# A change to a kernel

A Trainium2 kernel in raw Bass. Each change is traced through the code before it is run; then its result is given, and at the end why.

## The inputs

From the reference program:

~~~python
kernel_name = 'mk_seq_preln_d1_jaxref_r8_788ef5'
~~~

The reference program's inputs, by name, type and shape:

~~~text
L0_attn_x: float32 [16, 256, 256]
L0_attn_wq: float32 [256, 256]
L0_attn_wk: float32 [256, 256]
L0_attn_wv: float32 [256, 256]
L0_attn_wo: float32 [256, 256]
L0_ffn_gate_cp: float32 [2033]
L0_ffn_up_cp: float32 [2033]
L0_ffn_down_cp: float32 [2033]
~~~

## The kernel

This version passes the check below.

~~~python
from contextlib import ExitStack
import numpy as np
import concourse.bass as bass
from concourse import mybir
F32 = mybir.dt.float32
F32R = mybir.dt.float32r
BF16 = mybir.dt.bfloat16
ALU = mybir.AluOpType
ACT = mybir.ActivationFunctionType
AX = mybir.AxisListType
B, S, D = 16, 256, 256
H, DH = 16, 16
INTER = 1024
WINDOW = 32
AHEAD = WINDOW // 2
EPS = 1e-5
SCALE = DH ** -0.5
NEG = -1e30
SEQS = 2
T = SEQS * S
TURNS = B // SEQS
TT = T // 128
KB = D // 128
IB = INTER // 128
NP = H // 2
NG = H // 4
J1 = 128 - AHEAD
W1 = S - J1
W0 = 128 + AHEAD
SW = S + W1
STACK = 64
HP = NP // 2
DMA = 16
COMPRESSION = 128.9
NW = INTER * D
NC = max(16, int(NW / COMPRESSION))
NQ = NW // 128
TAPS, POWERS = 5, 4
CHUNKS = 3 * NQ // 512
def spline_grid():
    step = (NC - 1.0) / (NW - 1.0)
    first = np.clip(np.floor(np.arange(NQ) * 128 * step).astype(np.int64), 0, NC - 2)
    psi = np.arange(NQ) * 128 * step - first - 1.0
    return step, first, psi
STEP, FIRST, PSI = spline_grid()
COLUMNS = (np.arange(NQ).reshape(INTER, KB).T.reshape(-1), np.arange(NQ).reshape(D, IB).T.reshape(-1))
COLUMNS = (COLUMNS[0], COLUMNS[0], COLUMNS[1])
def spline_tables():
    p = np.arange(128) * STEP
    smooth = 0.5 * np.array([[0, 0, 2, 0, 0], [0, -1, 0, 1, 0], [-1, 4, -5, 2, 0], [-1, 3, -3, 1, 0]], np.float64)
    jump = 0.5 * np.array([[1, -2, 0, 2, -1], [1, -4, 6, -4, 1]], np.float64)
    binomial = ((1, 0, 0, 0), (1, 1, 0, 0), (1, 2, 1, 0), (1, 3, 3, 1))
    rows = np.zeros((3, 32, 2, 128), np.float64)
    for r in range(TAPS):
        for j in range(POWERS):
            for part, table in ((0, jump), (1, smooth)):
                for k in range(j, len(table)):
                    rows[:, r * POWERS + j, part] += table[k, r] * binomial[k][j] * p ** (k - j)
    rows[2] *= 0.5
    powers = np.zeros((3, 32, NQ), np.float64)
    for m in range(3):
        for j in range(POWERS):
            powers[m, j:TAPS * POWERS:POWERS] = PSI[COLUMNS[m]] ** j
    over = np.maximum(PSI[None, :] + p[:, None], 0.0) ** 2
    return (rows.reshape(96, -1).astype(np.float32), powers.reshape(96, -1).astype(np.float32),
            over.astype(np.float32))
PERIOD = 62.0
def steps_of_turn():
    table = [("x", 0, 1, -70.2, 0), ("la", 0, 2, -62.2, 3.4), ("lb", 0, 2, -57.5, 2.25),
             ("zt", 0, 2, -53.5, 0.19), ("qk", 0, 4, -45.4, 3.0), ("ld", 0, 2, -40.2, 3.16),
             ("s1", 0, 8, -25.9, 2.48), ("ld", 2, 2, -8.5, 6.19), ("mt", 0, 2, -7.3, 30.57),
             ("v", 0, 2, -3.4, 2.97), ("sc", 0, 8, -0.4, 3.31), ("s1", 8, 8, 5.8, 2.39),
             ("av", 0, 4, 7.4, 7.44), ("sc", 8, 8, 30.0, 3.93), ("ot", 0, 2, 32.4, 0.59),
             ("xr", 0, 2, 37.9, 11.59), ("on", 0, 2, 38.0, 31.28), ("av", 4, 4, 39.2, 7.25),
             ("wo", 0, 2, 41.3, 30.92), ("ma", 0, 2, 41.8, 32.5), ("mb", 0, 2, 44.1, 31.5),
             ("ot", 2, 2, 67.2, 0.21), ("z2", 0, 2, 75.6, 3.69), ("ga", 0, 8, 82.2, 3.68),
             ("up", 0, 8, 84.8, 3.83), ("ic", 0, 8, 87.6, 3.47), ("dn", 0, 8, 121.5, 2.9),
             ("y", 0, 2, 133.2, 8.72)]
    return [(what, n + i, at + gap * i) for what, n, count, at, gap in table for i in range(count)]
def all_steps():
    out = [(t * PERIOD + at, what, t, n) for t in range(TURNS) for what, n, at in steps_of_turn()]
    out += [(-70, "raw", 0, 0), (-51, "split", 0, 0), (-47, "tap", 0, 0)]
    out += [((-33, -30.5, -28)[u] if u < 3 else -27 + 6.5 * (u - 2), "ws", 0, u) for u in range(CHUNKS)]
    return [i[1:] for i in sorted(out, key=lambda i: i[0])]
STEPS = all_steps()
def count_steps():
    seen, out = {}, {}
    for what, t, n in STEPS:
        seen[what] = seen.get(what, 0) + 1
        out[what, t, n] = seen[what]
    return out
COUNT = count_steps()
def nth(what, t, n):
    return COUNT[what, t, n] if t >= 0 else 0
RING = ("zt", "qk", "v", "mt", "av", "ot", "on", "wo", "z2", "ga", "up", "dn")
PAIRS = ("s1", "sc", "ws")
def places(kinds, banks):
    at = {i: k for k, i in enumerate(STEPS)}
    free, had, bank, before = [-1] * banks, [None] * banks, {}, {}
    for k, (what, t, n) in enumerate(STEPS):
        if what in kinds and not (what == "dn" and n % 4):
            b = min(range(banks), key=lambda i: free[i])
            assert free[b] < k, (what, t, n)
            bank[what, t, n], before[what, t, n] = b, had[b]
            had[b] = what, t, n
            free[b] = at["y", t, n // 4] if what == "dn" else k
    return bank, before
RING_BANK, RING_BEFORE = places(RING, 4)
PAIR_BANK, PAIR_BEFORE = places(PAIRS, 2)
BEFORE = {**RING_BEFORE, **PAIR_BEFORE}
def build(nc, x, wqk, wv, wo, points, powers, rows, over, ident, identb, upper, out):
    ctx = ExitStack()
    with ctx:
        def sb(name, shape, dt=F32):
            return ctx.enter_context(nc.sbuf_tensor(name, shape, dt))
        def sem(name):
            return ctx.enter_context(nc.semaphore(name))
        ID = sb("ID", [128, 128])
        IDB = sb("IDB", [128, 128], BF16)
        UP = sb("UP", [128, 256], BF16)
        WQKh = sb("WQKh", [128, KB, 2 * D], F32R)
        WQKl = sb("WQKl", [128, KB, 2 * D], F32R)
        WV = sb("WV", [128, KB, 2 * D], F32R)
        WO = sb("WO", [128, KB, 2 * D], F32R)
        WGUh = sb("WGUh", [128, 2, KB, INTER], F32R)
        WGUl = sb("WGUl", [128, 2, KB, INTER], F32R)
        WD = sb("WD", [128, IB, 2 * D], F32R)
        X = sb("X", [128, TT, D])
        X1 = [sb(f"X1{i}", [128, TT, D]) for i in range(2)]
        Z = sb("Z", [128, TT, D])
        ST, MV, VE, RSTD = ([sb(f"{n}{i}", [128, TT] + w) for i in range(2)]
                            for n, w in (("ST", [6]), ("MV", [2]), ("VE", []), ("RSTD", [])))
        HALF = sb("HALF", [128, SEQS])
        ZT = sb("ZT", [128, 2, KB, T], F32R)
        YT = sb("YT", [128, 2, KB, T], F32R)
        OTT = sb("OTT", [128, 2, KB, S], F32R)
        QM = sb("QM", [128, SEQS, NP, S], F32R)
        KS = sb("KS", [128, SEQS, NP, S], F32R)
        QKS = [sb(f"QKS{i}", [128, 2, T], F32R) for i in range(3)]
        V = sb("V", [128, TT, H, 2, DH])
        M = sb("M", [128, SEQS, 2, H])
        P = sb("P", [128, 2, 4, SW])
        OT = sb("OT", [128, NG, S])
        R = sb("R", [128, TT, H])
        MT = sb("MT", [H, S], F32R)
        STAGED = [X[:, :, :].rearrange("p j d -> p (j d)").rearrange("p (a t) -> p a t", a=2).bitcast(F32R)] + [
            q[:, :, :] for q in QKS]
        RAW = P[:, :, :, :].rearrange("p a b c -> p (a b c)")
        with ExitStack() as early:
            TAP = early.enter_context(nc.sbuf_tensor("TAP", [96, NQ], F32))
            POWER = early.enter_context(nc.sbuf_tensor("POWER", [96, NQ], F32))
            OVER = early.enter_context(nc.sbuf_tensor("OVER", [128, NQ], F32))
            W = early.enter_context(nc.sbuf_tensor("W", [128, 4, 512], F32))
            ROWS = early.enter_context(nc.sbuf_tensor("ROWS", [96, 2, 128], F32))
        IN = sb("IN", [128, IB, 2, T], F32R)
        GU = sb("GU", [128, 2, T])
        ring = [ctx.enter_context(nc.psum_tensor(f"ring{i}", [128, 512], F32)) for i in range(4)]
        pairs = [ctx.enter_context(nc.psum_tensor(f"pair{i}", [128, 2, 512], F32)) for i in range(2)]
        ident_loaded, mask_loaded, raw_loaded, points_loaded, x_loaded = map(sem, (
            "ident_loaded", "mask_loaded", "raw_loaded", "points_loaded", "x_loaded"))
        qk_loaded = [[sem(f"qk_loaded{s}{h}") for h in range(2)] for s in range(SEQS)]
        m_loaded = [sem(f"m_loaded{s}") for s in range(SEQS)]
        xr_loaded, y_stored = ([[sem(f"{n}{i}{s}") for s in range(SEQS)] for i in range(2)]
                               for n in ("xr_loaded", "y_stored"))
        filled, raw_high, raw_low, tapped, ws_over, ws_sum, ws_high, ws_low = map(sem, (
            "filled", "raw_high", "raw_low", "tapped", "ws_over", "ws_sum", "ws_high", "ws_low"))
        zt_made, qk_made, v_made, s1_made, mt_made, sc_made, av_made, ot_made, on_made, wo_made, z2_made = map(sem, (
            "zt_made", "qk_made", "v_made", "s1_made", "mt_made", "sc_made", "av_made", "ot_made", "on_made",
            "wo_made", "z2_made"))
        ga_made, up_made, dn_made, ws_made = map(sem, ("ga_made", "up_made", "dn_made", "ws_made"))
        zt_high, qk_high, v_done, exp_done, av_done, on_high, z2_high, tanh_done, in_high = map(sem, (
            "zt_high", "qk_high", "v_done", "exp_done", "av_done", "on_high", "z2_high", "tanh_done", "in_high"))
        zt_low, qk_low, max_done, mt_done, recip_done, ot_done, on_low, wo_done, z2_low, ga_done, up_done, y_done = map(
            sem, ("zt_low", "qk_low", "max_done", "mt_done", "recip_done", "ot_done", "on_low", "wo_done", "z2_low",
                  "ga_done", "up_done", "y_done"))
        stats_done, mean_done, var_done, rstd_done, norm_done = ([sem(f"{n}{i}") for i in range(2)] for n in (
            "stats_done", "mean_done", "var_done", "rstd_done", "norm_done"))
        sel_done, in_low = map(sem, ("sel_done", "in_low"))
        N_QK, N_M = 6 * DMA, 2 * DMA
        def emptied(step):
            what, t, n = step
            if what == "dn":
                return y_done, nth("y", t, n // 4)
            done = {"zt": zt_low, "qk": qk_low, "v": v_done, "mt": mt_done, "av": av_done, "ot": ot_done, "on": on_low,
                    "wo": wo_done, "z2": z2_low, "ga": ga_done, "up": up_done, "s1": max_done, "sc": exp_done,
                    "ws": ws_sum}[what]
            return done, nth(*step)
        def bank(what, t, n):
            return ring[RING_BANK[what, t, n - n % 4 if what == "dn" else n]]
        def pair(what, t, n):
            return pairs[PAIR_BANK[what, t, n]]
        def halves(bk):
            return bk[:].rearrange("p (k t) -> p k t", k=2)
        def seq(buf, part, s):
            return buf[:, part, :, s * S:(s + 1) * S]
        def raw(i, n):
            return RAW[:, i * KB * D:(i + n) * KB * D].rearrange("p (k c) -> p k c", k=KB)
        def spline_part(u, part):
            m, j = divmod(u, 4)
            if m < 2:
                return (WGUh, WGUl)[part][:, m, j // 2, j % 2 * 512:(j % 2 + 1) * 512]
            return WD[:, 2 * j:2 * j + 2, part * D:(part + 1) * D]
        def spline_over(u):
            m, j = divmod(u, 4)
            if m < 2:
                return OVER[:].rearrange("p (o k) -> p k o", k=KB)[:, j // 2, j % 2 * 512:(j % 2 + 1) * 512]
            return OVER[:].rearrange("p (h i) -> p i h", i=IB)[:, 2 * j:2 * j + 2, :]
        def shaped(ap, u):
            return ap if u < 8 else ap.rearrange("p (a n) -> p a n", a=2)
        block = ctx.enter_context(nc.Block())
        @block.sync
        def _(sp):
            def tokens(dram, t, s, n):
                a = t * T + s * S
                return dram[a:a + n, :].rearrange("(j p) d -> p j d", p=128)
            for what, t, n in STEPS:
                if what == "raw":
                    sp.dma_start(X[:], tokens(x, 0, 0, T)).then_inc(x_loaded, DMA)
                    sp.dma_start(ID[:], ident).then_inc(ident_loaded, DMA)
                    sp.dma_start(raw(0, 2), wqk.rearrange("(k p) c -> p k c", p=128)).then_inc(raw_loaded, DMA)
                    sp.dma_start(raw(2, 1), wv.rearrange("(k p) c -> p k c", p=128)).then_inc(raw_loaded, DMA)
                    sp.dma_start(raw(3, 1), wo.rearrange("(k p) c -> p k c", p=128)).then_inc(raw_loaded, DMA)
                    for dst, src in ((IDB, identb), (UP, upper)):
                        sp.dma_start(dst[:], src).then_inc(mask_loaded, DMA)
                    for dst, src in ((TAP, points), (POWER, powers), (OVER, over)):
                        sp.dma_start(dst[:], src).then_inc(points_loaded, DMA)
                    sp.dma_start(ROWS[:], rows.rearrange("r (a p) -> r a p", a=2)).then_inc(points_loaded, DMA)
                elif what == "x" and t:
                    if t:
                        sp.wait_ge(zt_made, nth("zt", t - 1, 1))
                    if t:
                        sp.wait_ge(qk_loaded[0][0], N_QK * t)
                    if t:
                        sp.wait_ge(qk_loaded[1][0], N_QK * t)
                    sp.dma_start(X[:], tokens(x, t, 0, T)).then_inc(x_loaded, DMA)
                elif what == "ld":
                    q, h = divmod(n, 2)
                    sp.wait_ge(filled, 4)
                    if t:
                        sp.wait_ge(sc_made, nth("sc", t - 1, q * NP + h * HP + HP - 1))
                    for w in range(2):
                        sp.wait_ge(qk_low, nth("qk", t, 2 * h + w))
                        hi, lo = (STAGED[2 * h + w][:, part, q * S:(q + 1) * S].bitcast(F32) for part in range(2))
                        dst, parts = ((QM, (hi, lo, hi)), (KS, (hi, hi, lo)))[w]
                        for k, src in enumerate(parts):
                            sp.dma_start(dst[k:128:4, q, h * HP:(h + 1) * HP, :].bitcast(F32), src).then_inc(
                                qk_loaded[q][h], DMA)
                elif what == "mt":
                    sp.wait_ge(mt_done, nth("mt", t, n))
                    for a in range(2):
                        r = STACK * a + STACK - 1
                        sp.dma_start(QM[r:r + 1, n, :, :].bitcast(F32),
                                     MT[a * NP:(a + 1) * NP, :].bitcast(F32)).then_inc(m_loaded[n], DMA)
                elif what == "xr":
                    if t >= 2:
                        sp.wait_ge(y_stored[t % 2][n], DMA * (t // 2))
                    sp.dma_start(X1[t % 2][:, 2 * n:2 * n + 2, :], tokens(x, t, n, S)).then_inc(xr_loaded[t % 2][n], DMA)
                elif what == "y":
                    sp.wait_ge(y_done, nth("y", t, n))
                    sp.dma_start(tokens(out, t, n, S), X1[t % 2][:, 2 * n:2 * n + 2, :]).then_inc(y_stored[t % 2][n], DMA)
            for i in range(2):
                for s in range(SEQS):
                    sp.wait_ge(y_stored[i][s], DMA * TURNS // 2)
        @block.gpsimd
        def _(pool):
            nc.gpsimd.memset(HALF[:], -0.5).then_inc(filled, 1)
            pool.wait_ge(filled, 1)
            for what, t, n in STEPS:
                if what in ("la", "ma"):
                    i = 0 if what == "la" else 1
                    j = slice(2 * n, 2 * n + 2)
                    pool.wait_ge(var_done[i], nth(what, t, n))
                    nc.gpsimd.tensor_tensor(RSTD[i][:, j], VE[i][:, j], HALF[:], ALU.pow).then_inc(rstd_done[i], 1)
                elif what == "split":
                    nc.gpsimd.memset(QM[:].bitcast(F32), 0.0).then_inc(filled, 1)
                    pool.wait_ge(filled, 2)
                    nc.gpsimd.memset(KS[:].bitcast(F32), 1.0).then_inc(filled, 1)
                    pool.wait_ge(filled, 3)
                    nc.gpsimd.memset(V[:, :, :, 1, :], 1.0).then_inc(filled, 1)
                    pool.wait_ge(filled, 4)
                elif what == "ws":
                    pool.wait_ge(ws_high, n + 1)
                    nc.gpsimd.tensor_tensor(spline_part(n, 1), shaped(W[:, n % 4, :], n), spline_part(n, 0).bitcast(F32),
                                            ALU.subtract).then_inc(ws_low, 1)
                elif what == "sc" and n % 2:
                    k = n // 2 % 2
                    pool.wait_ge(exp_done, nth("sc", t, n))
                    nc.gpsimd.affine_select(out=P[:, k, :, 0:J1], in_=P[:, k, :, 0:J1], pattern=[[0, 4], [1, J1]],
                                            compare_op=ALU.is_ge, fill=0.0, base=AHEAD,
                                            channel_multiplier=-1).then_inc(sel_done, 1)
                    nc.gpsimd.affine_select(out=P[:, k, :, S:S + 128], in_=P[:, k, :, S:S + 128],
                                            pattern=[[0, 4], [1, 128]], compare_op=ALU.is_ge, fill=0.0,
                                            base=J1 + AHEAD - 128, channel_multiplier=-1).then_inc(sel_done, 1)
                elif what == "ic":
                    pool.wait_ge(in_high, nth("ic", t, n))
                    nc.gpsimd.tensor_tensor(IN[:, n, 1, :], GU[:, n % 2, :], IN[:, n, 0, :].bitcast(F32),
                                            ALU.subtract).then_inc(in_low, 1)
        @block.scalar
        def _(act):
            copy = lambda dst, src: nc.scalar.activation(dst, src, ACT.Copy)
            for what, t, n in STEPS:
                if what == "split":
                    act.wait_ge(raw_loaded, 3 * DMA)
                    copy(WQKh[:], raw(0, 2)).then_inc(raw_high, 1)
                    copy(WV[:, :, 0:D], raw(2, 1)).then_inc(raw_high, 1)
                    copy(WO[:, :, 0:D], raw(3, 1)).then_inc(raw_high, 1)
                elif what == "ws":
                    act.wait_ge(ws_sum, n + 1)
                    copy(spline_part(n, 0), shaped(W[:, n % 4, :], n)).then_inc(ws_high, 1)
                elif what == "zt":
                    act.wait_ge(zt_made, nth("zt", t, n))
                    if t:
                        act.wait_ge(v_made, nth("v", t - 1, 1))
                    copy(seq(ZT, 0, n), halves(bank(what, t, n))).then_inc(zt_high, 1)
                elif what == "qk":
                    act.wait_ge(qk_made, nth("qk", t, n))
                    if t:
                        act.wait_ge(qk_loaded[0][n // 2], N_QK * t)
                    if t:
                        act.wait_ge(qk_loaded[1][n // 2], N_QK * t)
                    copy(STAGED[n][:, 0, :], bank(what, t, n)[:]).then_inc(qk_high, 1)
                elif what == "v":
                    act.wait_ge(filled, 4)
                    act.wait_ge(v_made, nth("v", t, n))
                    if t:
                        act.wait_ge(av_made, nth("av", t - 1, 2 * NG - 1))
                    for j in range(2):
                        i = copy(V[:, 2 * n + j, :, 0, :],
                                 bank(what, t, n)[:, j * D:(j + 1) * D].rearrange("p (h c) -> p h c", c=DH))
                    i.then_inc(v_done, 1)
                elif what == "sc":
                    g = n // 2
                    act.wait_ge(sc_made, nth("sc", t, n))
                    if n % 2 == 0 and (g >= 2 or t):
                        act.wait_ge(av_made, nth("av", t, g - 2) if g >= 2 else nth("av", t - 1, 2 * NG - 2 + g))
                    if t == 0 and n == 0:
                        act.wait_ge(raw_low, 3)
                    nc.scalar.activation(P[:, g % 2, 2 * (n % 2):2 * (n % 2) + 2, :], pair(what, t, n)[:, :, 0:SW],
                                         ACT.Exp, scale=SCALE).then_inc(exp_done, 1)
                elif what == "av":
                    act.wait_ge(av_made, nth("av", t, n))
                    if n == 0:
                        if t:
                            act.wait_ge(ot_made, nth("ot", t - 1, 3))
                    elif n == NG:
                        act.wait_ge(ot_made, nth("ot", t, 1))
                    copy(OT[:, n % NG, :], bank(what, t, n)[:, 0:S]).then_inc(av_done, 1)
                elif what == "on":
                    act.wait_ge(on_made, nth("on", t, n))
                    if t + n:
                        act.wait_ge(wo_made, nth("wo", t, 0) if n else nth("wo", t - 1, 1))
                    copy(OTT[:, 0, :, :], halves(bank(what, t, n))).then_inc(on_high, 1)
                elif what == "z2":
                    act.wait_ge(z2_made, nth("z2", t, n))
                    if t:
                        act.wait_ge(up_made, nth("up", t - 1, IB - 1))
                    copy(seq(YT, 0, n), halves(bank(what, t, n))).then_inc(z2_high, 1)
                elif what == "ga":
                    act.wait_ge(ga_made, nth("ga", t, n))
                    if t or n >= 2:
                        act.wait_ge(in_low, nth("ic", t, n - 2) if n >= 2 else nth("ic", t - 1, IB - 2 + n))
                    nc.scalar.activation(GU[:, n % 2, :], bank(what, t, n)[:], ACT.Tanh, scale=0.5).then_inc(tanh_done, 1)
                elif what == "ic":
                    act.wait_ge(up_done, nth("up", t, n))
                    if t:
                        act.wait_ge(dn_made, nth("dn", t - 1, 2 * TT - 1))
                    copy(IN[:, n, 0, :], GU[:, n % 2, :]).then_inc(in_high, 1)
        @block.vector
        def _(dve):
            tt = nc.vector.tensor_tensor
            ts = nc.vector.tensor_scalar
            stt = nc.vector.scalar_tensor_tensor
            def low(dst, src, high):
                return tt(dst, src, high.bitcast(F32), ALU.subtract)
            for what, t, n in STEPS:
                if what == "split":
                    dve.wait_ge(raw_high, 3)
                    low(WQKl[:], raw(0, 2), WQKh[:]).then_inc(raw_low, 1)
                    low(WV[:, :, D:2 * D], raw(2, 1), WV[:, :, 0:D]).then_inc(raw_low, 1)
                    low(WO[:, :, D:2 * D], raw(3, 1), WO[:, :, 0:D]).then_inc(raw_low, 1)
                elif what == "tap":
                    dve.wait_ge(points_loaded, 4 * DMA)
                    tt(TAP[:], TAP[:], POWER[:], ALU.mult).then_inc(tapped, 1)
                elif what == "ws":
                    dve.wait_ge(ws_made, n + 1)
                    if n >= 4:
                        dve.wait_ge(ws_low, n - 3)
                    w, pr = shaped(W[:, n % 4, :], n), pair(what, t, n)
                    tt(w, shaped(pr[:, 0, :], n), spline_over(n), ALU.mult).then_inc(ws_over, 1)
                    dve.wait_ge(ws_over, n + 1)
                    tt(w, w, shaped(pr[:, 1, :], n), ALU.add).then_inc(ws_sum, 1)
                elif what in ("la", "ma"):
                    i, src = (0, X) if what == "la" else (1, X1[t % 2])
                    if what == "la":
                        dve.wait_ge(x_loaded, DMA * (t + 1))
                    else:
                        dve.wait_ge(wo_done, nth("wo", t, n))
                    js = (2 * n, 2 * n + 1)
                    for j in js:
                        last = nc.vector.bn_stats(ST[i][:, j, :], src[:, j, :])
                    last.then_inc(stats_done[i], 1)
                    dve.wait_ge(stats_done[i], nth(what, t, n))
                    for j in js:
                        last = nc.vector.bn_aggr(MV[i][:, j, :], ST[i][:, j, :])
                    last.then_inc(mean_done[i], 1)
                    dve.wait_ge(mean_done[i], nth(what, t, n))
                    ts(VE[i][:, js[0]:js[0] + 2], MV[i][:, js[0]:js[0] + 2, 1], EPS, None, ALU.add).then_inc(var_done[i], 1)
                elif what in ("lb", "mb"):
                    i, src, dst = (0, X, X) if what == "lb" else (1, X1[t % 2], Z)
                    dve.wait_ge(rstd_done[i], nth({"lb": "la", "mb": "ma"}[what], t, n))
                    for j in (2 * n, 2 * n + 1):
                        last = ts(dst[:, j, :], src[:, j, :], MV[i][:, j, 0:1], RSTD[i][:, j:j + 1], ALU.subtract, ALU.mult)
                    last.then_inc(norm_done[i], 1)
                elif what == "zt":
                    dve.wait_ge(zt_high, nth("zt", t, n))
                    low(seq(ZT, 1, n), halves(bank(what, t, n)), seq(ZT, 0, n)).then_inc(zt_low, 1)
                elif what == "qk":
                    dve.wait_ge(qk_high, nth("qk", t, n))
                    low(STAGED[n][:, 1, :], bank(what, t, n)[:], STAGED[n][:, 0, :]).then_inc(qk_low, 1)
                elif what == "s1":
                    s, p = divmod(n, NP)
                    dve.wait_ge(s1_made, nth("s1", t, n))
                    if p == 0:
                        if t:
                            dve.wait_ge(mt_made, nth("mt", t - 1, s))
                    for it, cols in ((0, slice(0, W0)), (1, slice(W0, W0 + S))):
                        i = nc.vector.tensor_reduce(out=M[:, s, it, :].rearrange("p (a k) -> p a k", a=2)[:, :, p],
                                                    in_=pair(what, t, n)[:, :, cols], axis=AX.X, op=ALU.max, negate=True)
                    i.then_inc(max_done, 1)
                elif what == "mt":
                    dve.wait_ge(mt_made, nth("mt", t, n))
                    if t + n:
                        dve.wait_ge(m_loaded[1 - n], N_M * (t + n))
                    nc.vector.tensor_copy(MT[:], bank(what, t, n)[0:H, 0:S]).then_inc(mt_done, 1)
                elif what == "ot":
                    dve.wait_ge(ot_made, nth("ot", t, n))
                    if t:
                        dve.wait_ge(z2_made, nth("z2", t - 1, n // 2))
                    heads = bank(what, t, n)[:].rearrange("p (h c) -> p h c", c=2 * DH)
                    nc.vector.reciprocal(R[:, n, :], heads[:, :, DH]).then_inc(recip_done, 1)
                    dve.wait_ge(recip_done, nth("ot", t, n))
                    tt(Z[:, n, :].rearrange("p (h c) -> p h c", c=DH), heads[:, :, 0:DH],
                       R[:, n, :].unsqueeze(2).broadcast_to([128, H, DH]), ALU.mult).then_inc(ot_done, 1)
                elif what == "on":
                    dve.wait_ge(on_high, nth("on", t, n))
                    low(OTT[:, 1, :, :], halves(bank(what, t, n)), OTT[:, 0, :, :]).then_inc(on_low, 1)
                elif what == "wo":
                    dve.wait_ge(xr_loaded[t % 2][n], DMA * (t // 2 + 1))
                    dve.wait_ge(wo_made, nth("wo", t, n))
                    x1 = X1[t % 2][:, 2 * n:2 * n + 2, :]
                    tt(x1, x1, halves(bank(what, t, n)), ALU.add).then_inc(wo_done, 1)
                elif what == "z2":
                    dve.wait_ge(z2_high, nth("z2", t, n))
                    low(seq(YT, 1, n), halves(bank(what, t, n)), seq(YT, 0, n)).then_inc(z2_low, 1)
                elif what == "ga":
                    gu = GU[:, n % 2, :]
                    dve.wait_ge(tanh_done, nth("ga", t, n))
                    stt(out=gu, in0=gu, scalar=1.0, in1=bank(what, t, n)[:], op0=ALU.add, op1=ALU.mult).then_inc(ga_done, 1)
                elif what == "up":
                    gu = GU[:, n % 2, :]
                    dve.wait_ge(up_made, nth("up", t, n))
                    dve.wait_ge(ga_done, nth("ga", t, n))
                    tt(gu, gu, bank(what, t, n)[:], ALU.mult).then_inc(up_done, 1)
                elif what == "y":
                    dve.wait_ge(dn_made, nth("dn", t, 4 * n + 3))
                    x1 = X1[t % 2][:, 2 * n:2 * n + 2, :]
                    tt(x1, x1, halves(bank("dn", t, 4 * n)), ALU.add).then_inc(y_done, 1)
        @block.tensor
        def _(pe):
            mm = nc.tensor.matmul
            turn_to = nc.tensor.transpose
            def turn_rows(bk, src, s, done):
                for k in range(KB):
                    for it in range(2):
                        i = turn_to(bk[:, k * S + it * 128:k * S + (it + 1) * 128],
                                    src[:, 2 * s + it, k * 128:(k + 1) * 128], ID[:])
                i.then_inc(done, 1)
            def columns(b, wh, wl, act, done):
                for kb in range(KB):
                    mm(b[:], wh[:, kb], act[:, 0, kb, :], start=kb == 0, stop=False)
                    mm(b[:], wh[:, kb], act[:, 1, kb, :], start=False, stop=False)
                    i = mm(b[:], wl[:, kb], act[:, 0, kb, :], start=False, stop=kb == KB - 1)
                i.then_inc(done, 1)
            def rows_of(b, first, blocks, act, w):
                for k in blocks:
                    mm(b, act(k, 0), w[:, k, 0:D], start=first and k == 0, stop=False, skip_group_check=True)
                    mm(b, act(k, 0), w[:, k, D:2 * D], start=False, stop=False, skip_group_check=True)
                    i = mm(b, act(k, 1), w[:, k, 0:D], start=False, stop=False, skip_group_check=True)
                return i
            for what, t, n in STEPS:
                if BEFORE.get((what, t, n)):
                    pe.wait_ge(*emptied(BEFORE[what, t, n]))
                if what in RING:
                    bk = bank(what, t, n)
                if what == "raw":
                    pe.wait_ge(ident_loaded, DMA)
                elif what == "ws":
                    pe.wait_ge(tapped, 1)
                    m, j = divmod(n, 4)
                    for part in range(2):
                        i = mm(pair(what, t, n)[:, part, :], ROWS[32 * m:32 * m + 32, part, :],
                               TAP[32 * m:32 * m + 32, j * 512:(j + 1) * 512], start=True, stop=True)
                    i.then_inc(ws_made, 1)
                elif what == "zt":
                    pe.wait_ge(norm_done[0], nth("lb", t, n))
                    turn_rows(bk, X, n, zt_made)
                elif what == "qk":
                    pe.wait_ge(raw_low, 3)
                    pe.wait_ge(zt_low, nth("zt", t, 1))
                    cols = slice(n * 128, (n + 1) * 128)
                    columns(bk, WQKh[:, :, cols], WQKl[:, :, cols], ZT, qk_made)
                elif what == "v":
                    pe.wait_ge(zt_low, nth("zt", t, 1))
                    for j in range(2):
                        i = rows_of(bk[:, j * D:(j + 1) * D], j == 0, range(KB),
                                    lambda k, part: ZT[:, part, k, (2 * n + j) * 128:(2 * n + j + 1) * 128], WV)
                    i.then_inc(v_made, 1)
                elif what == "s1":
                    s, p = divmod(n, NP)
                    if p % HP == 0:
                        pe.wait_ge(qk_loaded[s][p // HP], N_QK * (t + 1))
                    if n == 0 and t == 0:
                        pe.wait_ge(mask_loaded, 2 * DMA)
                    pr = pair(what, t, n)
                    for it, c, w in ((0, 0, W0), (1, W0, S)):
                        for a in range(2):
                            r = slice(STACK * a, STACK * a + STACK - 1)
                            mm(pr[:, a, c:c + w], QM[r, s, p, it * 128:(it + 1) * 128], KS[r, s, p, 0:w],
                               start=it == 0, stop=False, skip_group_check=True)
                    for a in range(2):
                        i = mm(pr[:, a, AHEAD:AHEAD + 384].rearrange("p (i j) -> p i j", j=128)[:, 0:3:2, :],
                               IDB[:], UP[:].rearrange("p (i j) -> p i j", i=2), start=False, stop=True,
                               skip_group_check=True)
                    i.then_inc(s1_made, 1)
                elif what == "mt":
                    pe.wait_ge(max_done, nth("s1", t, n * NP + NP - 1))
                    for it in range(2):
                        i = turn_to(bk[0:H, it * 128:(it + 1) * 128], M[:, n, it, :], ID[:])
                    i.then_inc(mt_made, 1)
                elif what == "sc":
                    s, p = divmod(n, NP)
                    if p == 0:
                        pe.wait_ge(m_loaded[s], N_M * (t + 1))
                    pr = pair(what, t, n)
                    for jt, c, w in ((0, 0, S), (1, S, W1)):
                        for a in range(2):
                            r = slice(STACK * a, STACK * (a + 1))
                            i = mm(pr[:, a, c:c + w], KS[r, s, p, jt * 128:(jt + 1) * 128], QM[r, s, p, S - w:S],
                                   start=jt == 0, stop=jt == 1, skip_group_check=True)
                    i.then_inc(sc_made, 1)
                elif what == "av":
                    pe.wait_ge(v_done, nth("v", t, 1))
                    pe.wait_ge(sel_done, nth("sc", t, 2 * n + 1) // 2 * 2)
                    for jt, c, w in ((0, 0, S), (1, S, W1)):
                        for hl in range(4):
                            i = mm(bk[32 * hl:32 * hl + 32, S - w:S],
                                   V[:, n // NG * 2 + jt, n % NG * 4 + hl, :, :].rearrange("p a c -> p (a c)"),
                                   P[:, n % 2, hl, c:c + w], start=jt == 0, stop=jt == 1)
                    i.then_inc(av_made, 1)
                elif what == "ot":
                    pe.wait_ge(av_done, nth("av", t, n // 2 * NG + NG - 1))
                    for g in range(NG):
                        i = turn_to(bk[:, g * 128:(g + 1) * 128], OT[:, g, n % 2 * 128:(n % 2 + 1) * 128], ID[:])
                    i.then_inc(ot_made, 1)
                elif what == "on":
                    pe.wait_ge(ot_done, nth("ot", t, 2 * n + 1))
                    turn_rows(bk, Z, n, on_made)
                elif what == "wo":
                    pe.wait_ge(on_low, nth("on", t, n))
                    for j in range(2):
                        i = rows_of(bk[:, j * D:(j + 1) * D], j == 0, range(KB),
                                    lambda k, part: OTT[:, part, k, j * 128:(j + 1) * 128], WO)
                    i.then_inc(wo_made, 1)
                elif what == "z2":
                    pe.wait_ge(norm_done[1], nth("mb", t, n))
                    turn_rows(bk, Z, n, z2_made)
                elif what in ("ga", "up"):
                    pe.wait_ge(ws_low, 8)
                    pe.wait_ge(z2_low, nth("z2", t, 1))
                    inner = slice(n * 128, (n + 1) * 128)
                    m = ("ga", "up").index(what)
                    columns(bk, WGUh[:, m, :, inner], WGUl[:, m, :, inner], YT, (ga_made, up_made)[m])
                elif what == "dn":
                    pe.wait_ge(ws_low, CHUNKS)
                    pe.wait_ge(in_low, nth("ic", t, IB - 1))
                    j, part = divmod(n, 2)
                    i = rows_of(bk[:, j % 2 * D:(j % 2 + 1) * D], j % 2 == 0,
                                range(part * IB // 2, (part + 1) * IB // 2),
                                lambda k, hl: IN[:, k, hl, j * 128:(j + 1) * 128], WD)
                    i.then_inc(dn_made, 1)
def kernel(L0_attn_x, L0_attn_wq, L0_attn_wk, L0_attn_wv, L0_attn_wo, L0_ffn_gate_cp, L0_ffn_up_cp,
           L0_ffn_down_cp):
    import ml_dtypes
    import concourse.bacc as bacc
    from concourse.bass_utils import run_bass_kernel_spmd
    def windows(cp, columns):
        cp = np.asarray(cp)
        at = np.clip(FIRST[columns][None, :] + np.arange(-1, TAPS - 1)[:, None], 0, NC - 1)
        rows = np.zeros((32, NQ), np.float32)
        rows[:TAPS * POWERS] = np.repeat(cp[at], POWERS, axis=0)
        return rows
    def by_head(w):
        return np.asarray(w).reshape(2, HP, 2, DH, D).transpose(4, 0, 2, 3, 1).reshape(D, 2, 128)
    rows, powers, over = spline_tables()
    upper = np.triu(np.ones((128, 128)), 1) * NEG
    arrays = {
        "x": np.asarray(L0_attn_x).reshape(B * S, D),
        "wqk": np.stack([by_head(L0_attn_wq), by_head(L0_attn_wk)], axis=2).reshape(D, 2 * D),
        "wv": np.asarray(L0_attn_wv).T,
        "wo": np.asarray(L0_attn_wo).T,
        "points": np.concatenate([windows(c, q) for c, q in zip((L0_ffn_gate_cp, L0_ffn_up_cp, L0_ffn_down_cp), COLUMNS)]),
        "powers": powers,
        "rows": rows,
        "over": over,
        "ident": np.eye(128, dtype=np.float32),
        "identb": np.eye(128, dtype=ml_dtypes.bfloat16),
        "upper": np.concatenate([upper, np.zeros((128, AHEAD)), upper[:, :J1]], axis=1).astype(ml_dtypes.bfloat16),
    }
    arrays = {k: np.ascontiguousarray(v) for k, v in arrays.items()}
    nc = bacc.Bacc("TRN2", target_bir_lowering=False, num_devices=1)
    args = [nc.dram_tensor(k, v.shape, mybir.dt.from_np(v.dtype), kind="ExternalInput").ap()
            for k, v in arrays.items()]
    out = nc.dram_tensor("out", (B * S, D), F32, kind="ExternalOutput").ap()
    build(nc, *args, out)
    r = run_bass_kernel_spmd(nc, [arrays], core_ids=[0])
    return r.results[0]["out"].reshape(B, S, D)
~~~

## The check

Each version is built for the chip and then run in the instruction-level simulator with its race detector on. The run must end, and the outputs must be finite and agree with the reference within bounds. A version can fail by a data race, a semaphore race, a deadlock, NaN or inf, wrong values, a read of memory that it has not written, or a refusal by the build. The simulator fills memory that was never written with NaN and refuses most reads of bytes that still belong to an earlier tile.

## Change 1, to the kernel above

~~~diff
--- before.py
+++ after.py
@@ -64,23 +64,32 @@
     over = np.maximum(PSI[None, :] + p[:, None], 0.0) ** 2
     return (rows.reshape(96, -1).astype(np.float32), powers.reshape(96, -1).astype(np.float32),
             over.astype(np.float32))
-PERIOD = 62.0
+PERIOD = 65.96
+def steps(table):
+    return [(what, n + by * i, at + gap * i) for what, n, count, by, at, gap in table for i in range(count)]
+def steps_of_start():
+    return steps([("raw", 0, 1, 1, -100.24, 0), ("split", 0, 1, 1, -63.32, 0), ("tap", 0, 1, 1, -54.24, 0),
+                  ("ws", 0, 4, 2, -45.21, 6.09), ("ws", 1, 4, 2, -45.18, 6.09),
+                  ("ws", 8, 4, 1, 24.16, 6.37)])
 def steps_of_turn():
-    table = [("x", 0, 1, -70.2, 0), ("la", 0, 2, -62.2, 3.4), ("lb", 0, 2, -57.5, 2.25),
-             ("zt", 0, 2, -53.5, 0.19), ("qk", 0, 4, -45.4, 3.0), ("ld", 0, 2, -40.2, 3.16),
-             ("s1", 0, 8, -25.9, 2.48), ("ld", 2, 2, -8.5, 6.19), ("mt", 0, 2, -7.3, 30.57),
-             ("v", 0, 2, -3.4, 2.97), ("sc", 0, 8, -0.4, 3.31), ("s1", 8, 8, 5.8, 2.39),
-             ("av", 0, 4, 7.4, 7.44), ("sc", 8, 8, 30.0, 3.93), ("ot", 0, 2, 32.4, 0.59),
-             ("xr", 0, 2, 37.9, 11.59), ("on", 0, 2, 38.0, 31.28), ("av", 4, 4, 39.2, 7.25),
-             ("wo", 0, 2, 41.3, 30.92), ("ma", 0, 2, 41.8, 32.5), ("mb", 0, 2, 44.1, 31.5),
-             ("ot", 2, 2, 67.2, 0.21), ("z2", 0, 2, 75.6, 3.69), ("ga", 0, 8, 82.2, 3.68),
-             ("up", 0, 8, 84.8, 3.83), ("ic", 0, 8, 87.6, 3.47), ("dn", 0, 8, 121.5, 2.9),
-             ("y", 0, 2, 133.2, 8.72)]
-    return [(what, n + i, at + gap * i) for what, n, count, at, gap in table for i in range(count)]
+    return steps([("x", 0, 1, 1, -90.73, 0), ("la", 0, 2, 1, -73.48, 2.94), ("lb", 0, 2, 1, -69.39, 2.04),
+                  ("zt", 0, 2, 1, -67.01, 2.26), ("ld", 0, 2, 1, -63.89, 2.47),
+                  ("qk", 0, 4, 1, -59.74, 2.32), ("s1", 0, 8, 1, -31.77, 3.0),
+                  ("mk", 0, 8, 1, -31.73, 3.0), ("ld", 2, 2, 1, -26.2, 11.38),
+                  ("mt", 0, 2, 1, -8.27, 30.74), ("v", 0, 2, 1, -4.51, 0.23),
+                  ("s1", 8, 8, 1, -2.08, 3.0), ("sc", 0, 8, 1, -2.06, 3.0),
+                  ("mk", 8, 8, 1, -2.04, 3.0), ("av", 0, 4, 1, 6.33, 6.06),
+                  ("xr", 0, 2, 1, 15.16, 10.27), ("ot", 0, 2, 1, 30.97, 0.02),
+                  ("on", 0, 2, 1, 33.45, 33.19), ("sc", 8, 8, 1, 34.22, 3.0),
+                  ("wo", 0, 2, 1, 36.87, 31.62), ("ma", 0, 2, 1, 37.5, 33.46),
+                  ("mb", 0, 2, 1, 41.1, 32.49), ("av", 4, 4, 1, 41.51, 6.04),
+                  ("ot", 2, 2, 1, 62.85, 1.63), ("z2", 0, 2, 1, 74.66, 1.43),
+                  ("ga", 0, 8, 1, 81.68, 4.01), ("up", 0, 8, 1, 83.34, 3.93),
+                  ("ic", 0, 8, 1, 84.26, 3.91), ("dn", 0, 8, 1, 115.89, 3),
+                  ("y", 0, 2, 1, 132.77, 11.01)])
 def all_steps():
-    out = [(t * PERIOD + at, what, t, n) for t in range(TURNS) for what, n, at in steps_of_turn()]
-    out += [(-70, "raw", 0, 0), (-51, "split", 0, 0), (-47, "tap", 0, 0)]
-    out += [((-33, -30.5, -28)[u] if u < 3 else -27 + 6.5 * (u - 2), "ws", 0, u) for u in range(CHUNKS)]
+    out = [(at, what, 0, n) for what, n, at in steps_of_start()]
+    out += [(t * PERIOD + at, what, t, n) for t in range(TURNS) for what, n, at in steps_of_turn()]
     return [i[1:] for i in sorted(out, key=lambda i: i[0])]
 STEPS = all_steps()
 def count_steps():
@@ -181,8 +190,10 @@
             what, t, n = step
             if what == "dn":
                 return y_done, nth("y", t, n // 4)
+            if what == "s1":
+                return max_done, nth("mk", t, n)
             done = {"zt": zt_low, "qk": qk_low, "v": v_done, "mt": mt_done, "av": av_done, "ot": ot_done, "on": on_low,
-                    "wo": wo_done, "z2": z2_low, "ga": ga_done, "up": up_done, "s1": max_done, "sc": exp_done,
+                    "wo": wo_done, "z2": z2_low, "ga": ga_done, "up": up_done, "sc": exp_done,
                     "ws": ws_sum}[what]
             return done, nth(*step)
         def bank(what, t, n):
@@ -195,13 +206,15 @@
             return buf[:, part, :, s * S:(s + 1) * S]
         def raw(i, n):
             return RAW[:, i * KB * D:(i + n) * KB * D].rearrange("p (k c) -> p k c", k=KB)
+        def chunk(u):
+            return (u % 2, u // 2) if u < 8 else (2, u - 8)
         def spline_part(u, part):
-            m, j = divmod(u, 4)
+            m, j = chunk(u)
             if m < 2:
                 return (WGUh, WGUl)[part][:, m, j // 2, j % 2 * 512:(j % 2 + 1) * 512]
             return WD[:, 2 * j:2 * j + 2, part * D:(part + 1) * D]
         def spline_over(u):
-            m, j = divmod(u, 4)
+            m, j = chunk(u)
             if m < 2:
                 return OVER[:].rearrange("p (o k) -> p k o", k=KB)[:, j // 2, j % 2 * 512:(j % 2 + 1) * 512]
             return OVER[:].rearrange("p (h i) -> p i h", i=IB)[:, 2 * j:2 * j + 2, :]
@@ -417,15 +430,15 @@
                 elif what == "qk":
                     dve.wait_ge(qk_high, nth("qk", t, n))
                     low(STAGED[n][:, 1, :], bank(what, t, n)[:], STAGED[n][:, 0, :]).then_inc(qk_low, 1)
-                elif what == "s1":
+                elif what == "mk":
                     s, p = divmod(n, NP)
-                    dve.wait_ge(s1_made, nth("s1", t, n))
+                    dve.wait_ge(s1_made, nth("mk", t, n))
                     if p == 0:
                         if t:
                             dve.wait_ge(mt_made, nth("mt", t - 1, s))
                     for it, cols in ((0, slice(0, W0)), (1, slice(W0, W0 + S))):
                         i = nc.vector.tensor_reduce(out=M[:, s, it, :].rearrange("p (a k) -> p a k", a=2)[:, :, p],
-                                                    in_=pair(what, t, n)[:, :, cols], axis=AX.X, op=ALU.max, negate=True)
+                                                    in_=pair("s1", t, n)[:, :, cols], axis=AX.X, op=ALU.max, negate=True)
                     i.then_inc(max_done, 1)
                 elif what == "mt":
                     dve.wait_ge(mt_made, nth("mt", t, n))
@@ -494,13 +507,18 @@
                     bk = bank(what, t, n)
                 if what == "raw":
                     pe.wait_ge(ident_loaded, DMA)
-                elif what == "ws":
+                elif what == "ws" and (n % 2 or n >= 8):
                     pe.wait_ge(tapped, 1)
-                    m, j = divmod(n, 4)
+                    us = (n - 1, n) if n < 8 else (n,)
+                    if n < 8 and BEFORE.get((what, t, n - 1)):
+                        pe.wait_ge(*emptied(BEFORE[what, t, n - 1]))
                     for part in range(2):
-                        i = mm(pair(what, t, n)[:, part, :], ROWS[32 * m:32 * m + 32, part, :],
-                               TAP[32 * m:32 * m + 32, j * 512:(j + 1) * 512], start=True, stop=True)
-                    i.then_inc(ws_made, 1)
+                        for u in us:
+                            m, j = chunk(u)
+                            i = mm(pair(what, t, u)[:, part, :], ROWS[32 * m:32 * m + 32, part, :],
+                                   TAP[32 * m:32 * m + 32, j * 512:(j + 1) * 512], start=True, stop=True)
+                            if part:
+                                i.then_inc(ws_made, 1)
                 elif what == "zt":
                     pe.wait_ge(norm_done[0], nth("lb", t, n))
                     turn_rows(bk, X, n, zt_made)
@@ -519,21 +537,23 @@
                     s, p = divmod(n, NP)
                     if p % HP == 0:
                         pe.wait_ge(qk_loaded[s][p // HP], N_QK * (t + 1))
-                    if n == 0 and t == 0:
-                        pe.wait_ge(mask_loaded, 2 * DMA)
                     pr = pair(what, t, n)
                     for it, c, w in ((0, 0, W0), (1, W0, S)):
                         for a in range(2):
                             r = slice(STACK * a, STACK * a + STACK - 1)
                             mm(pr[:, a, c:c + w], QM[r, s, p, it * 128:(it + 1) * 128], KS[r, s, p, 0:w],
                                start=it == 0, stop=False, skip_group_check=True)
+                elif what == "mk":
+                    if n == 0 and t == 0:
+                        pe.wait_ge(mask_loaded, 2 * DMA)
+                    pr = pair("s1", t, n)
                     for a in range(2):
                         i = mm(pr[:, a, AHEAD:AHEAD + 384].rearrange("p (i j) -> p i j", j=128)[:, 0:3:2, :],
                                IDB[:], UP[:].rearrange("p (i j) -> p i j", i=2), start=False, stop=True,
                                skip_group_check=True)
                     i.then_inc(s1_made, 1)
                 elif what == "mt":
-                    pe.wait_ge(max_done, nth("s1", t, n * NP + NP - 1))
+                    pe.wait_ge(max_done, nth("mk", t, n * NP + NP - 1))
                     for it in range(2):
                         i = turn_to(bk[0:H, it * 128:(it + 1) * 128], M[:, n, it, :], ID[:])
                     i.then_inc(mt_made, 1)
~~~

### Trace

1. Hunks in order.
- Timing: `PERIOD` 62.0 to 65.96. `steps` is new and has a stride `by`; `raw`, `split`, `tap` and `ws` move into `steps_of_start`. A new kind `mk` appears and every position moves.
- `emptied`: `s1` maps to `max_done, nth("mk", t, n)`.
- `chunk(u)` replaces `divmod(u, 4)` in the spline views.
- DVE: the max reduction moves from `s1` to `mk`.
- PE: `ws` runs in twos at odd n; the mask matmuls move to `mk`; `mt` waits on an `mk` count.

2. Order of `ws`. The even rows give -45.21, -39.12, -33.03, -26.94 and the odd rows -45.18, -39.09, -33.00, -26.91; 8..11 sit at 24.16, 30.53, 36.90, 43.27. The sorted order is 0,1,...,11, so waits such as `ws_high, n + 1` and `ws_low, n - 3` still count by n.

3. Does the `ws` pairing block itself? At even n PE passes only the top wait. At n=1 it issues part 0 for u=0,1, then part 1 for u=0 (`ws_made`=1) and u=1 (`ws_made`=2). DVE at ws0 needs 1, and nothing stands between ws0 and ws1 on PE. Pair banks by least recent use: ws0 pair0, ws1 pair1, ws2 pair0 after ws0, ws3 pair1 after ws1, ws4 pair0, ws5 pair1. Then s1(0) at -31.77 takes pair0 after ws4, s1(1) at -28.77 pair1 after ws5, ws6 pair0 after s1(0), ws7 pair1 after s1(1). The top wait covers n, and `pe.wait_ge(*emptied(BEFORE[what, t, n - 1]))` repeats that of n-1. For ws6 this is `max_done`>=1, from mk(0) at -31.73, already passed.

4. Two row tiles in one bank? u even has m=0 (partitions 0..31), u odd m=1 (32..63). The Trainium skill's PSUM page says different row tiles must not write one bank at the same time. Here they write different `pairs` tensors; each [128,2,512] fp32 tensor gives each part its own 2 KiB bank. At n>=8 `us` holds one chunk. ROWS and TAP start at the same partitions 0, 32 or 64.

5. `chunk` contents: u=0..7 cover m=0,1 with j=0..3, and 8..11 cover m=2, j=0..3. `shaped` switches at u<8, matching the WD view. `ga` and `up` wait `ws_low, 8`, all of gate and up; `dn` waits for 12. PE, `spline_part` and `spline_over` all use `chunk`.

6. Can PE wait for a mask matmul it has not reached? `places` frees an `s1` bank at its own step, though it stays in use until `mk`. Two pair steps between s1(n) and mk(n) would make the second wait on `max_done` that PE itself must still feed. First half at t=0: s1 -31.77+3i, mk -31.73+3i, no pair step within 0.04 (ws5 -33.00, ws6 -26.94). Second half: s1(8+i) -2.08+3i, sc(i) -2.06+3i, mk -2.04+3i: one sc between, in the other pair. Next turn in frame t: s1(t+1,i) 34.19+3i, sc(t,8+i) 34.22+3i, mk 34.23+3i: again one. ws10 at 36.90 precedes 37.19; ws11 at 43.27 follows mk at 43.23. The third pair step always comes after `mk`, so no cycle.

7. Does sc between s1 and mk disturb the sum? s1 starts each bank with `start=it == 0`, columns 0..143; the `it`=1 matmul overwrites 144..399 where bits are clear; `mk` adds on 16..143 and 272..399. A `first_mm` clears only its own bank, and sc writes the other pair, so the bits survive. `s1_made` now rises on the last mk matmul. DVE waits `nth("mk", t, n)` and reads `pair("s1", t, n)`. s1 and mk follow one order, so counts agree. IDB and UP are first read at mk(0), under the moved `mask_loaded` wait.

8. SP order. ld(0) now precedes qk, so SP waits on a later `qk_low`. Steps behind it in frame t: ld(t+1,0) 2.07, ld(t+1,1) 4.54, then y(t-2,1) 11.86, xr(t) 15.16, mt(t,1) 22.47. ld(t+1,1) clears after qk 13.18 and sc(t,7) 18.94. Do those need anything queued behind? sc(t,0..7) needs mt(t,0) at -8.27, already past. qk on ACT needs earlier turns' `qk_loaded` only. `y_stored` is waited on only by SP. ld(t+1,2) at 39.76 needs sc(t,11) at 43.22, fed by mt(t,1). x(t+2) at 41.19 follows it and needs its `qk_loaded[1][0]`; la(t+2) at 58.44 comes later. At t=0, ld(2) -26.2 precedes x(1) -24.77. None closes a cycle.

9. Do other waits point forwards?
- P: sc(12) 46.22 after av4 41.51; sc(14) 52.22 after av5 47.55; sc(4) 9.94 after av0 6.33.
- V: v(t,0) -4.51 after av(t-1,7) at -6.33.
- ZT: zt(t+1,0) -1.05 after v(t,1) -4.28.
- OT: av(0) 6.33 after ot(t-1,3) -1.48.
- OTT: on(1) 66.64 after wo(0) 36.87.
- Z: ot 30.97 after z2(t-1,1) 10.13.
- GU: ga(2) 89.70 after ic(0) 84.26.
- IN: ic 84.26 after dn(t-1,7) 70.93.
- M: mk(t+1,0) 34.23 after mt(t,0) -8.27; mt(t,0) after mk(7) at -10.73, and mt(1) 22.47 after mk(15) at 18.96.
- X1: xr(t+2) 147.08 after y(t,1) 143.78.

10. Ring: dn holds one bank 115.89..132.77 and another 127.89..143.78, two at most, so `assert free[b] < k` keeps a candidate among four. IN and GU overlay TAP, POWER, W, OVER and ROWS; the last ws is 43.27, the first ga 81.68. `ga_made`, `up_done` and `in_low` order PE, DVE and Pool reads before those writes; IN block 7 over W[2] and W[3] follows ga(7), which waits ic(5) on Pool, after its ws work.

11. Start-up: zt now precedes split. Weights are first needed at qk, under `raw_low, 3`. TAP is made at -54.24 before ws via `tapped`. ld waits `filled, 4`, and Pool reaches split without SP beyond x and raw.

12. The riskiest new access is the mk matmul adding to a bank after an sc on PE. The alternating pairs and `return max_done, nth("mk", t, n)` close it. No fault was found; a pass is forecast.

Verdict before the run: it passes the check (chance of passing: 90 in 100).

### Result

The version passed the check. It also gave the right result on a Trainium2 chip.

## Why change 1 passed

A near version deadlocked:

~~~text
DeadlockException: Deadlock detected!
simulate(): machine quiescent with 5 timeline(s) still parked — deadlock:
  Core 0: SP is stuck at I-65 (EventSemaphore, just after kernel.py:225): y_stored00 (Sem115) is 0 and must be >= 64. Nothing found on this core adds to it.
  Core 0: ACT is stuck at I-249 (EventSemaphore, just after kernel.py:298): barrier_Pool_Activation_PE_DVE_SP_release (Sem97) is 0 and must be >= 1. PL I-258 (EventSemaphore) would add 4, but comes 1 instruction after I-257, where PL is stuck.
[cut]
~~~

From that version to this one:

~~~diff
--- before.py
+++ after.py
@@ -65,12 +65,27 @@
     return (rows.reshape(96, -1).astype(np.float32), powers.reshape(96, -1).astype(np.float32),
             over.astype(np.float32))
-PERIOD = 62.0
+PERIOD = 65.96
 def steps(table):
     return [(what, n + by * i, at + gap * i) for what, n, count, by, at, gap in table for i in range(count)]
 def steps_of_start():
-    return steps([("raw", 0, 1, 1, -80, 0), ("split", 0, 1, 1, -61, 0), ("tap", 0, 1, 1, -53, 0),
-                  ("ws", 0, 4, 2, -44, 5), ("ws", 1, 4, 2, -43.95, 5), ("ws", 8, 4, 1, 10, 5)])
+    return steps([("raw", 0, 1, 1, -100.24, 0), ("split", 0, 1, 1, -63.32, 0), ("tap", 0, 1, 1, -54.24, 0),
+                  ("ws", 0, 4, 2, -45.21, 6.09), ("ws", 1, 4, 2, -45.18, 6.09),
+                  ("ws", 8, 4, 1, 24.16, 6.37)])
 def steps_of_turn():
-    return steps([])
+    return steps([("x", 0, 1, 1, -90.73, 0), ("la", 0, 2, 1, -73.48, 2.94), ("lb", 0, 2, 1, -69.39, 2.04),
+                  ("zt", 0, 2, 1, -67.01, 2.26), ("ld", 0, 2, 1, -63.89, 2.47),
+                  ("qk", 0, 4, 1, -59.74, 2.32), ("s1", 0, 8, 1, -31.77, 3.0),
+                  ("mk", 0, 8, 1, -31.73, 3.0), ("ld", 2, 2, 1, -26.2, 11.38),
+                  ("mt", 0, 2, 1, -8.27, 30.74), ("v", 0, 2, 1, -4.51, 0.23),
+                  ("s1", 8, 8, 1, -2.08, 3.0), ("sc", 0, 8, 1, -2.06, 3.0),
+                  ("mk", 8, 8, 1, -2.04, 3.0), ("av", 0, 4, 1, 6.33, 6.06),
+                  ("xr", 0, 2, 1, 15.16, 10.27), ("ot", 0, 2, 1, 30.97, 0.02),
+                  ("on", 0, 2, 1, 33.45, 33.19), ("sc", 8, 8, 1, 34.22, 3.0),
+                  ("wo", 0, 2, 1, 36.87, 31.62), ("ma", 0, 2, 1, 37.5, 33.46),
+                  ("mb", 0, 2, 1, 41.1, 32.49), ("av", 4, 4, 1, 41.51, 6.04),
+                  ("ot", 2, 2, 1, 62.85, 1.63), ("z2", 0, 2, 1, 74.66, 1.43),
+                  ("ga", 0, 8, 1, 81.68, 4.01), ("up", 0, 8, 1, 83.34, 3.93),
+                  ("ic", 0, 8, 1, 84.26, 3.91), ("dn", 0, 8, 1, 115.89, 3),
+                  ("y", 0, 2, 1, 132.77, 11.01)])
 def all_steps():
     out = [(at, what, 0, n) for what, n, at in steps_of_start()]
~~~

The easiest break is the split of `s1` from `mk`. `places` frees an `s1` pair at its own step, though PE adds the mask later. The code keeps this right by `return max_done, nth("mk", t, n)`: the next user waits for the reduction that follows the mask. That wait would block PE if it came before its `mk`. The table avoids this: at most one pair step falls between, as with `s1` at -2.08, `sc` at -2.06 and `mk` at -2.04, and it takes the other pair.

The near version shows something plainer. Its `steps_of_turn` returns `steps([])`, so no `y` step exists. SP still ends with `sp.wait_ge(y_stored[i][s], DMA * TURNS // 2)`, which is 16 * 8 // 2 = 64. The message agrees: `y_stored00` is 0, must be >= 64, and nothing found adds to it. ACT has run out of work and waits at the closing barrier, likely because SP never arrives.

In this version the `y` rows supply four turns of each parity, 4 * 16 = 64 on each `y_stored`. The rule is in the code: a counted wait needs that many increments. That run tests neither the `mk` split nor any turn's order.

The trace in hindsight. The forecast was right. Steps 6 and 7 decided it: one `sc` at most between `s1` and `mk`, in the other pair, and a bank released only by `max_done`. One slip: step 11 says zt now precedes split, but the old table already had zt at -53.5 and split at -51; nothing rested on it. No other false step was found. The trace did not count the 64 that SP awaits at the end; step 8 only places `y_stored` on SP. The result settles the queue order of steps 8 and 9 and the overlay of step 10 for this table. No step rested on left-out lines.

To carry over. When a kernel's engine programs come from one step table and a step is split in two, check that bank release follows the later half, that no reuse of the bank is listed between the halves, and that the table still yields every increment a closing wait counts.
